# A change to a kernel

A Trainium2 kernel in Tile for eight cores. Each change is traced through the code before it is run; then its result is given, and at the end why.

## The reference

~~~python
import numpy as np
import jax
import jax.numpy as jnp
def _softmax(x, axis=-1):
    return jax.nn.softmax(x, axis=axis)
def _gelu(x):
    return jax.nn.gelu(x, approximate=True)
def _silu(x):
    return jax.nn.silu(x)
def _sigmoid(x):
    return jax.nn.sigmoid(x)
def _layernorm(x, axis=-1, eps=1e-05):
    m = jnp.mean(x, axis=axis, keepdims=True)
    v = jnp.var(x, axis=axis, keepdims=True)
    return (x - m) / jnp.sqrt(v + eps)
def _scatter_add(tgt, idx, src, axis=0):
    return tgt.at[idx].add(src)
def _segment_sum(src, seg, n):
    return jax.ops.segment_sum(src, seg, n)
kernel_name = 'mk_adj_resnorm_d2_adj_r2_282e44'
def setup_float32(seed: int=0):
    np.random.seed(seed)
    _w = jnp.asarray
    def _rec_inputs():
        import jax
        import jax.numpy as jnp
        _gk = jax.random.key(0)
        x = -0.0002928 + 1 * jax.random.normal(jax.random.fold_in(_gk, 1), (8, 1024, 128), jnp.float32)
        _a = jax.random.bernoulli(jax.random.fold_in(_gk, 2), 0.00390625, (1024, 1024))
        _a = jnp.logical_or(_a, jnp.swapaxes(_a, -1, -2))
        _a = jnp.logical_or(_a, jnp.eye(1024, dtype=bool))
        _af = _a.astype(jnp.float32)
        _af = _af * jax.random.uniform(jax.random.fold_in(_gk, 3), (1024, 1024), jnp.float32, 0.05, 1)
        adj = _af
        return (x, adj)
    x, adj = _rec_inputs()
    def _L0_gnn_setup():
        import jax, jax.numpy as jnp
        import numpy as np
        N = 2048
        NFEAT, NHID, NCLASS = (128, 256, 128)
        B = 4
        def _slconv(x, adj, S, W):
            support = jnp.einsum('bnf,fh->bnh', x, W)
            weighting = adj * S
            return jnp.einsum('nm,bmh->bnh', weighting, support)
        key = jax.random.key(0)
        ks = jax.random.split(key, 6)
        x = jax.random.normal(ks[0], (B, N, NFEAT), dtype=jnp.float32)
        adj = jax.random.uniform(ks[1], (N, N), dtype=jnp.float32)
        S = jnp.ones((N, N), dtype=jnp.float32)
        W1 = jax.random.normal(ks[2], (NFEAT, NHID), dtype=jnp.float32) / np.sqrt(NFEAT)
        W2 = jax.random.normal(ks[3], (NHID, 2 * NHID), dtype=jnp.float32) / np.sqrt(NHID)
        W3 = jax.random.normal(ks[4], (2 * NHID, NCLASS), dtype=jnp.float32) / np.sqrt(2 * NHID)
        return {'x': x, 'adj': adj, 'S': S, 'W1': W1, 'W2': W2, 'W3': W3}
    _L0_gnn_all = _L0_gnn_setup()
    _L0_gnn_in = {k: v for k, v in _L0_gnn_all.items() if k in ('W1', 'W2', 'W3')}
    del _L0_gnn_all
    def _L1_gnn_setup():
        import jax, jax.numpy as jnp
        import numpy as np
        B, T, D, H = (64, 1024, 128, 128)
        MAX_SKIP = 4
        def _lstm_last(Wih, Whh, bih, bhh, xs):
            N, _, Hd = xs.shape
            bias = bih + bhh
            def step(carry, x_t):
                h, c = carry
                g = x_t @ Wih.T + h @ Whh.T + bias
                i, f, gg, o = jnp.split(g, 4, axis=-1)
                c = jax.nn.sigmoid(f) * c + jax.nn.sigmoid(i) * jnp.tanh(gg)
                h = jax.nn.sigmoid(o) * jnp.tanh(c)
                return ((h, c), None)
            init = (jnp.zeros((N, Hd), xs.dtype), jnp.zeros((N, Hd), xs.dtype))
            (h_last, _), _ = jax.lax.scan(step, init, jnp.swapaxes(xs, 0, 1))
            return h_last
        key = jax.random.key(0)
        ks = jax.random.split(key, 8)
        s = 0.05
        x = jax.random.normal(ks[0], (B, T, D), jnp.float32)
        adj = jax.random.uniform(ks[1], (T, T), jnp.float32) / T
        Wg0 = jax.random.normal(ks[2], (D, H), jnp.float32) * s
        bg0 = jnp.zeros((H,), jnp.float32)
        Wg1 = jax.random.normal(ks[3], (H, H), jnp.float32) * s
        bg1 = jnp.zeros((H,), jnp.float32)
        Wih = jax.random.normal(ks[4], (MAX_SKIP, 4 * H, H), jnp.float32) * s
        Whh = jax.random.normal(ks[5], (MAX_SKIP, 4 * H, H), jnp.float32) * s
        bih = jax.random.normal(ks[6], (MAX_SKIP, 4 * H), jnp.float32) * s
        bhh = jax.random.normal(ks[7], (MAX_SKIP, 4 * H), jnp.float32) * s
        return dict(x=x, adj=adj, Wg0=Wg0, bg0=bg0, Wg1=Wg1, bg1=bg1, Wih=Wih, Whh=Whh, bih=bih, bhh=bhh)
    _L1_gnn_all = _L1_gnn_setup()
    _L1_gnn_in = {k: v for k, v in _L1_gnn_all.items() if k in ('Wg0', 'bg0', 'Wg1', 'bg1', 'Wih', 'Whh', 'bih', 'bhh')}
    del _L1_gnn_all
    return {'x': x, 'adj': adj, 'L0_gnn_W1': _L0_gnn_in['W1'], 'L0_gnn_W2': _L0_gnn_in['W2'], 'L0_gnn_W3': _L0_gnn_in['W3'], 'L1_gnn_Wg0': _L1_gnn_in['Wg0'], 'L1_gnn_bg0': _L1_gnn_in['bg0'], 'L1_gnn_Wg1': _L1_gnn_in['Wg1'], 'L1_gnn_bg1': _L1_gnn_in['bg1'], 'L1_gnn_Wih': _L1_gnn_in['Wih'], 'L1_gnn_Whh': _L1_gnn_in['Whh'], 'L1_gnn_bih': _L1_gnn_in['bih'], 'L1_gnn_bhh': _L1_gnn_in['bhh']}
def reference_float32(x, adj, L0_gnn_W1, L0_gnn_W2, L0_gnn_W3, L1_gnn_Wg0, L1_gnn_bg0, L1_gnn_Wg1, L1_gnn_bg1, L1_gnn_Wih, L1_gnn_Whh, L1_gnn_bih, L1_gnn_bhh):
    import jax
    import jax.numpy as jnp
    def _L0_gnn_ref(x, adj, S, W1, W2, W3):
        import jax, jax.numpy as jnp
        import numpy as np
        N = 2048
        NFEAT, NHID, NCLASS = (128, 256, 128)
        B = 4
        def _slconv(x, adj, S, W):
            support = jnp.einsum('bnf,fh->bnh', x, W)
            weighting = adj * S
            return jnp.einsum('nm,bmh->bnh', weighting, support)
        h = jax.nn.relu(_slconv(x, adj, S, W1))
        h = jax.nn.relu(_slconv(h, adj, S, W2))
        return _slconv(h, adj, S, W3)
    def _L1_gnn_ref(x, adj, Wg0, bg0, Wg1, bg1, Wih, Whh, bih, bhh):
        import jax, jax.numpy as jnp
        import numpy as np
        B, T, D, H = (64, 1024, 128, 128)
        MAX_SKIP = 4
        def _lstm_last(Wih, Whh, bih, bhh, xs):
            N, _, Hd = xs.shape
            bias = bih + bhh
            def step(carry, x_t):
                h, c = carry
                g = x_t @ Wih.T + h @ Whh.T + bias
                i, f, gg, o = jnp.split(g, 4, axis=-1)
                c = jax.nn.sigmoid(f) * c + jax.nn.sigmoid(i) * jnp.tanh(gg)
                h = jax.nn.sigmoid(o) * jnp.tanh(c)
                return ((h, c), None)
            init = (jnp.zeros((N, Hd), xs.dtype), jnp.zeros((N, Hd), xs.dtype))
            (h_last, _), _ = jax.lax.scan(step, init, jnp.swapaxes(xs, 0, 1))
            return h_last
        h = jax.nn.relu(jnp.einsum('ts,bsh->bth', adj, x @ Wg0 + bg0))
        h = jax.nn.relu(jnp.einsum('ts,bsh->bth', adj, h @ Wg1 + bg1))
        Bv, Tv, Hd = h.shape
        for p in range(1, MAX_SKIP + 1):
            nw = Tv // p
            wins = h[:, :nw * p, :].reshape(Bv * nw, p, Hd)
            last = _lstm_last(Wih[p - 1], Whh[p - 1], bih[p - 1], bhh[p - 1], wins)
            idx = jnp.arange(nw) * p + (p - 1)
            h = h.at[:, idx, :].set(last.reshape(Bv, nw, Hd))
        return h
    x = _layernorm(x + _L0_gnn_ref(x, adj, adj, L0_gnn_W1, L0_gnn_W2, L0_gnn_W3), axis=-1)
    x = _layernorm(x + _L1_gnn_ref(x, adj, L1_gnn_Wg0, L1_gnn_bg0, L1_gnn_Wg1, L1_gnn_bg1, L1_gnn_Wih, L1_gnn_Whh, L1_gnn_bih, L1_gnn_bhh), axis=-1)
    return x
_drawn_inputs = setup_float32
def setup_float32(seed=0):
    import zlib
    import numpy as np
    out = dict(_drawn_inputs(seed))
    spreads = {'L1_gnn_bg0': (0.0, 0.1), 'L1_gnn_bg1': (0.0, 0.487)}
    factors = {'L1_gnn_Whh': 8.0, 'L1_gnn_bih': 3.003, 'L1_gnn_bhh': 3.059}
    for name, (base, spread) in spreads.items():
        noise = np.random.default_rng([zlib.crc32(name.encode()), seed]).standard_normal(out[name].shape)
        drawn = base * np.exp(spread * noise) if base else spread * noise
        out[name] = jnp.asarray(drawn.astype(out[name].dtype))
    for name, factor in factors.items():
        out[name] = (out[name] * factor).astype(out[name].dtype)
    return out
def setup_inputs():
    return {k: jnp.asarray(v).astype(jnp.bfloat16) for k, v in setup_float32(0).items()}
def reference(**inputs):
    out = reference_float32(**{k: v.astype(jnp.float32) for k, v in inputs.items()})
    return jax.tree.map(lambda v: v.astype(jnp.bfloat16), out)
~~~

## The kernel

This version passes the check below.

~~~python
from contextlib import ExitStack
import concourse.bass as bass
import concourse.tile as tile
from concourse import mybir
from concourse.replica_groups import get_cc_xor_peer_info
ENG = mybir.EngineType
BF = mybir.dt.bfloat16
F32 = mybir.dt.float32
ACT = mybir.ActivationFunctionType
ALU = mybir.AluOpType
PSUM = bass.MemoryType.PSUM
P = 128
EPS = 1e-5
STREAMS = ((0, 384), (384, 768), (768, 1024))
GATES = (1, 0, 3, 2)
def input_shard_spec():
    return {"x": (("core_a", "core_b", "hbm"), None, None)}
def kernel(tc, ins, outs):
    nc = tc.nc
    out = outs[0]
    x, adj = ins["x"], ins["adj"]
    with (
        tc.tile_pool(name="const", bufs=1) as const,
        tc.tile_pool(name="work", bufs=2) as work,
        tc.tile_pool(name="cell", bufs=4) as cell,
    ):
        ones = const.tile([P, 512], BF, name="ones")
        nc.vector.memset(ones[:], 1.0)
        xs = const.tile([P, 8, P], BF, name="xs")
        nc.scalar.dma_start(out=xs[:], in_=x[0].rearrange("(t p) f -> p t f", p=P))
        w1 = const.tile([P, 256], BF, name="w1")
        nc.scalar.dma_start(out=w1[:], in_=ins["L0_gnn_W1"][:, :])
        at = const.tile([P, 8, 1024], BF, name="at")
        wt = const.tile([P, 8, 1024], BF, name="wt")
        for nt in range(8):
            nc.sync.dma_start_transpose(
                out=at[:, :, nt * P:(nt + 1) * P], in_=adj[nt * P:(nt + 1) * P, :]
            )
        w2 = const.tile([P, 2, 512], BF, name="w2")
        nc.sync.dma_start(out=w2[:], in_=ins["L0_gnn_W2"].rearrange("(k p) h -> p k h", p=P))
        w3 = const.tile([P, 4, P], BF, name="w3")
        nc.sync.dma_start(out=w3[:], in_=ins["L0_gnn_W3"].rearrange("(k p) h -> p k h", p=P))
        wg = []
        for l in range(2):
            t = const.tile([P, P], BF, name=f"wg{l}")
            nc.sync.dma_start(out=t[:], in_=ins[f"L1_gnn_Wg{l}"][:, :])
            wg.append(t)
        bg0 = const.tile([P, P], BF, name="bg0")
        nc.sync.dma_start(out=bg0[:], in_=ins["L1_gnn_bg0"].rearrange("(o h) -> o h", o=1).to_broadcast([P, P]))
        bg1_all = const.tile([P, P], BF, name="bg1_all")
        nc.sync.dma_start(out=bg1_all[:], in_=ins["L1_gnn_bg1"].rearrange("(o h) -> o h", o=1).to_broadcast([P, P]))
        wihT = const.tile([P, 1, 2048], BF, name="wihT")
        whhT = const.tile([P, 1, 1536], BF, name="whhT")
        nc.sync.dma_start_transpose(out=wihT[:], in_=ins["L1_gnn_Wih"].rearrange("s g h -> (s g) h"))
        nc.sync.dma_start_transpose(out=whhT[:], in_=ins["L1_gnn_Whh"][1:4].rearrange("s g h -> (s g) h"))
        bias = const.tile([P, 2048], BF, name="bias")
        nc.gpsimd.memset(bias[:], 0.0)
        nc.sync.dma_start(out=bias[0:1, :], in_=ins["L1_gnn_bih"].rearrange("(o s) g -> o (s g)", o=1))
        nc.sync.dma_start(out=bias[1:2, :], in_=ins["L1_gnn_bhh"].rearrange("(o s) g -> o (s g)", o=1))
        mhalf = const.tile([P, 8], F32, name="mhalf")
        nc.vector.memset(mhalf[:], -0.5)
        frac = const.tile([P, 1], BF, name="frac")
        nc.vector.memset(frac[:], 1.0 / P)
        ident = const.tile([P, P], BF, name="ident")
        nc.gpsimd.memset(ident[:], 1.0)
        nc.gpsimd.affine_select(
            out=ident[:], in_=ident[:], pattern=[[-1, P]], base=0, channel_multiplier=1,
            compare_op=ALU.is_equal, fill=0.0,
        )
        warm = work.tile([P, 1], BF, name="warm")
        nc.scalar.activation(warm[:], ones[:, 0:1], ACT.Sigmoid)
        early = const.tile([P, 2, 2, P], BF, name="early")
        late = const.tile([P, 3, 2, P], BF, name="late")
        mine = [early[:], late[:, 0], late[:, 1], late[:, 2]]
        every = [const.tile([P, 8, 2, 2, P], BF, name="every0")]
        every += [const.tile([P, 8, 2, P], BF, name=f"every{i}") for i in range(1, 4)]
        def centered(t, k, name):
            s = work.tile([P, k], F32, name="s" + name)
            for i in range(0, k, 2):
                nc.vector.tensor_reduce(
                    out=s[:, i:i + 2], in_=t[:, i:i + 2, :], axis=mybir.AxisListType.X, op=ALU.add, negate=True
                )
            nc.vector.tensor_scalar_mul(out=s[:], in0=s[:], scalar1=1.0 / P)
            c = const.tile([P, k, P], BF, name="c" + name)
            nc.gpsimd.tensor_tensor(
                out=c[:], in0=t[:], in1=s[:].rearrange("p (k o) -> p k o", o=1).to_broadcast([P, k, P]), op=ALU.add
            )
            return c
        yb = const.tile([P, 1024], BF, name="yb")
        sq = const.tile([P, 1024], BF, name="sq")
        u0 = const.tile([P, 8, P], BF, name="u0")
        rstd = const.tile([P, 8], F32, name="rstd")
        toss = const.tile([P, 2], F32, name="toss")
        h0T = const.tile([P, 1024], BF, name="h0T")
        u1 = const.tile([P, 8, P], BF, name="u1")
        x1T = const.tile([P, 1024], BF, name="x1T")
        epst = const.tile([P, 1], F32, name="epst")
        nc.vector.memset(epst[:], EPS)
        cmat = const.tile([P, P + 1], BF, name="cmat")
        nc.gpsimd.memset(cmat[:, P:], 1.0 / P)
        nc.gpsimd.tensor_scalar(out=cmat[:, :P], in0=ident[:], scalar1=1.0 / P, scalar2=None, op0=ALU.subtract)
        H = const.tile([P, 1024], BF, name="H")
        last = const.tile([P, 256], BF, name="last")
        psum = ExitStack()
        banks = psum.enter_context(tc.tile_pool(name="banks", bufs=8, space=PSUM))
        if True:
            free = [banks.tile([P, 512], F32, name="bank") for _ in range(8)]
            a2p = [[free.pop(0) for nh in range(2)] for c in range(2)]
            def mm():
                free.append(free.pop(0))
                return free[-1]
            def take():
                return free.pop(0)
            ps = mm()
            for i in range(8):
                nc.tensor.matmul(ps[:], lhsT=ones[:, :P], rhs=ones[:], start=True, stop=True)
            h1 = const.tile([P, 8, 256], BF, name="h1")
            def layer2(i):
                for nh in range(i // 4 + 1):
                    hi = min(i + 1, nh * 4 + 4)
                    for c in range(2):
                        nc.tensor.matmul(
                            a2p[c][nh][:, :hi * P - nh * 512], lhsT=h1[:, i, c * P:(c + 1) * P],
                            rhs=wt[:, i, nh * 512:hi * P], start=i == nh * 4, stop=i == 7, skip_group_check=True,
                        )
                    if nh == i // 4:
                        for mt in range(i):
                            for c in range(2):
                                nc.tensor.matmul(
                                    a2p[c][nh][:, i * P - nh * 512:(i + 1) * P - nh * 512],
                                    lhsT=h1[:, mt, c * P:(c + 1) * P], rhs=wt[:, mt, i * P:(i + 1) * P],
                                    start=False, stop=False, skip_group_check=True,
                                )
            manual = ExitStack()
            manual.enter_context(tc.manual_schedule(engines={ENG.PE, ENG.Activation, ENG.DVE, ENG.Pool, ENG.SP}))
            a1s = [None] * 8
            def layer1(nt):
                ns = slice(nt * P, (nt + 1) * P)
                nc.vector.tensor_tensor(out=wt[:, :, ns], in0=at[:, :, ns], in1=at[:, :, ns], op=ALU.mult)
                ps = mm()
                for mt in range(8):
                    nc.tensor.matmul(ps[:, :P], lhsT=xs[:, mt, :], rhs=wt[:, mt, ns], start=mt == 0, stop=mt == 7)
                a1s[nt] = work.tile([P, P], BF, name="a1")
                nc.scalar.activation(a1s[nt][:], ps[:, :P], ACT.Copy)
            def expand1(nt):
                ps = mm()
                nc.tensor.matmul(ps[:, :256], lhsT=a1s[nt][:], rhs=w1[:], start=True, stop=True)
                nc.scalar.activation(h1[:, nt, :], ps[:, :256], ACT.Relu)
            xT = const.tile([P, 512], BF, name="xT")
            xcT = const.tile([P, 512], BF, name="xcT")
            def turn():
                ps = mm()
                for mt in range(4):
                    nc.tensor.matmul(ps[:, mt * P:(mt + 1) * P], lhsT=xs[:, mt, :], rhs=ident[:], start=True, stop=True)
                nc.scalar.activation(xT[:], ps[:], ACT.Copy)
            def center():
                ps = mm()
                nc.tensor.matmul(ps[:], lhsT=cmat[:, :P], rhs=xT[:], start=True, stop=True)
                nc.scalar.activation(xcT[:], ps[:], ACT.Copy)
            for nt in range(8):
                layer1(nt)
                if nt == 0:
                    turn()
                if nt:
                    expand1(nt - 1)
                if nt == 1:
                    center()
                if nt > 1:
                    layer2(nt - 2)
            expand1(7)
            layer2(6)
            layer2(7)
            xc = centered(xs[:, 4:8, :], 4, "x")
            w3c = centered(w3, 4, "w")
            s3 = const.tile([P, 8, P], BF, name="s3")
            a2 = const.tile([P, 2, 1024], BF, name="a2")
            h2 = const.tile([P, 4, 1024], BF, name="h2")
            def evac_relu(eng, out, ps):
                if eng:
                    nc.vector.tensor_scalar_max(out=out, in0=ps, scalar1=0.0)
                else:
                    nc.scalar.activation(out, ps, ACT.Relu)
            def evac(eng, out, ps):
                if eng:
                    nc.vector.tensor_copy(out=out, in_=ps)
                else:
                    nc.scalar.activation(out, ps, ACT.Copy)
            def hidden(nh, hcs):
                ns = slice(nh * 512, nh * 512 + 512)
                for hc in hcs:
                    ps = mm()
                    for k in range(2):
                        nc.tensor.matmul(ps[:], lhsT=w2[:, k, hc * P:(hc + 1) * P], rhs=a2[:, k, ns], start=k == 0, stop=k == 1)
                    evac_relu(hc % 2, h2[:, hc, ns], ps[:])
            def support(nh):
                ps = mm()
                for q in range(4):
                    nt = nh * 4 + q
                    for k in range(4):
                        nc.tensor.matmul(
                            ps[:, q * P:(q + 1) * P], lhsT=h2[:, k, nt * P:(nt + 1) * P], rhs=w3c[:, k, :],
                            start=k == 0, stop=k == 3,
                        )
                evac(1 - nh, s3[:, nh * 4:nh * 4 + 4, :], ps[:].rearrange("p (a b) -> p a b", a=4))
            def aggregate(pt, lhs, w, lo, hi, mts, start=False):
                for mt in mts:
                    nc.tensor.matmul(
                        pt, lhsT=lhs[:, mt, :], rhs=w[:, mt, lo:hi], start=start and mt == 0, stop=mt == 7,
                        skip_group_check=True,
                    )
            for nh in range(2):
                for c in range(2):
                    evac(c, a2[:, c, nh * 512:nh * 512 + 512], a2p[c][nh][:])
            free += [t for pair in a2p for t in pair]
            hidden(0, range(4))
            hidden(1, range(4))
            support(0)
            support(1)
            nc.scalar.activation(toss[:, 0:1], s3[:, 4, 0:1], ACT.Sqrt, bias=epst[:], scale=0.0)
        yp = [None] * 4
        def third(nh, m0):
            for g in range(2):
                q = nh * 2 + g
                if m0 == 0:
                    yp[q] = mm()[:, :256]
                    for i in range(2 * nh):
                        nc.tensor.matmul(
                            yp[q][:, i * P:i * P + P], lhsT=xc[:, q * 2 + i - 4, :], rhs=ident[:], start=i == 0, stop=False,
                            skip_group_check=True,
                        )
                aggregate(yp[q], s3, wt, q * 256, q * 256 + 256, range(m0, m0 + 4), start=nh == 0)
        def squares(q):
            qs = slice(q * 256, q * 256 + 256)
            nc.scalar.activation(sq[:, qs], yp[q] if q > 1 else yb[:, qs], ACT.Square)
        def plain(eng, q):
            qs = slice(q * 256, q * 256 + 256)
            if q < 2:
                nc.vector.tensor_tensor(out=yb[:, qs], in0=yp[q], in1=xcT[:, qs], op=ALU.add)
            else:
                evac(eng, yb[:, qs], yp[q])
        def scale(nh):
            ts = slice(nh * 4, nh * 4 + 4)
            vp = mm()
            for q in range(4):
                lo = nh * 512 + q * P
                nc.tensor.matmul(vp[:, q:q + 1], lhsT=sq[:, lo:lo + P], rhs=frac[:], start=True, stop=True)
            nc.scalar.activation(rstd[:, ts], vp[:, :4], ACT.Sqrt, bias=epst[:])
            nc.vector.reciprocal(out=rstd[:, ts], in_=rstd[:, ts])
        def first_weights(nh):
            ps = mm()
            for q in range(4):
                lo = nh * 512 + q * P
                nc.tensor.matmul(ps[:, q * P:(q + 1) * P], lhsT=yb[:, lo:lo + P], rhs=wg[0][:], start=True, stop=True)
            for q in range(4):
                nt = nh * 4 + q
                nc.vector.scalar_tensor_tensor(
                    out=u0[:, nt, :], in0=ps[:, q * P:(q + 1) * P], scalar=rstd[:, nt:nt + 1], in1=bg0[:],
                    op0=ALU.mult, op1=ALU.add,
                )
        row = nc.dram_tensor("rstd_row", [1024], F32)
        rstd_all = const.tile([P, 1024], F32, name="rstd_all")
        def residual():
            nc.sync.dma_start(out=row[:].rearrange("(t p) -> p t", p=P), in_=rstd[:])
            nc.sync.dma_start(out=rstd_all[:], in_=row[:].rearrange("(o n) -> o n", o=1).to_broadcast([P, 1024]))
            nc.gpsimd.tensor_tensor(out=x1T[:], in0=yb[:], in1=rstd_all[:], op=ALU.mult)
        third(0, 0)
        third(0, 4)
        plain(1, 0)
        squares(0)
        plain(1, 1)
        squares(1)
        third(1, 0)
        scale(0)
        first_weights(0)
        third(1, 4)
        squares(2)
        squares(3)
        plain(0, 2)
        plain(1, 3)
        hp = [None] * 4
        def first(nh, m0, m1):
            for mt in range(m0, m1):
                for g in range(2):
                    q = nh * 2 + g
                    if mt == 0:
                        hp[q] = mm()[:, :256]
                    aggregate(hp[q], u0, at, q * 256, q * 256 + 256, (mt,), start=True)
        up = [None] * 4
        def rectify(nh):
            for g in range(2):
                q = nh * 2 + g
                evac_relu(g, h0T[:, q * 256:q * 256 + 256], hp[q])
        def second_weights(nh):
            for g in range(2):
                q = nh * 2 + g
                up[q] = mm()
                for i in range(2):
                    nt = q * 2 + i
                    nc.tensor.matmul(
                        up[q][:, i * P:i * P + P], lhsT=h0T[:, nt * P:(nt + 1) * P], rhs=wg[1][:], start=True, stop=True
                    )
                nc.vector.tensor_tensor(
                    out=u1[:, q * 2:q * 2 + 2, :], in0=up[q][:, :256].rearrange("p (a b) -> p a b", a=2),
                    in1=bg1_all[:].rearrange("p (o h) -> p o h", o=1).to_broadcast([P, 2, P]), op=ALU.add,
                )
        first(0, 0, 4)
        scale(1)
        first_weights(1)
        residual()
        nc.scalar.activation(toss[:, 1:2], rstd[:, 4:5], ACT.Sigmoid)
        first(1, 0, 4)
        first(0, 4, 8)
        rectify(0)
        first(1, 4, 7)
        second_weights(0)
        first(1, 7, 8)
        rectify(1)
        sp = [None] * 3
        def second(i, m0):
            lo, hi = STREAMS[i]
            if m0 == 0:
                sp[i] = take() if i == 2 else mm()
            aggregate(sp[i][:, :hi - lo], u1, at, lo, hi, range(m0, m0 + 4), start=m0 == 0)
        def settle(i, eng):
            lo, hi = STREAMS[i]
            evac_relu(eng, H[:, lo:hi], sp[i][:, :hi - lo])
        slots = [(1, 0, q * 256, 256, {}) for q in range(4)]
        for p in (2, 3, 4):
            parts = STREAMS if p > 2 else [(q * 256, q * 256 + 256) for q in range(4)]
            states = [{} for _ in parts]
            slots += [(p, t, lo // p, hi // p - lo // p, st) for t in range(p) for (lo, hi), st in zip(parts, states)]
        last_slot = len(slots) - 1
        gate = [None] * len(slots)
        held = [None] * len(slots)
        tmp = [{} for _ in slots]
        def columns(i):
            p, t, w0, nw, _ = slots[i]
            return H[:, p * w0 + t:p * w0 + t + p * (nw - 1) + 1:p]
        def biases(i, first=True):
            p, t, w0, nw, _ = slots[i]
            if p == 1:
                held[i] = pair = [take() for _ in range(2)]
                view = pair[0].rearrange("p (a b) -> p a b", a=2)
                gate[i] = ([None, view[:, 0, :], view[:, 1, :], pair[1][:, :256]], view)
            else:
                held[i] = [take()]
                view = held[i][0].rearrange("p (a b) -> p a b", a=4)[:, :, :nw]
                gate[i] = ([view[:, s, :] for s in range(4)], view[:, 0 if t else 1:3, :])
            if first:
                for s in (0, 1, 2, 3)[t == 0:]:
                    bias_of(i, s)
        def bias_of(i, s):
            p, t, w0, nw, _ = slots[i]
            col = (p - 1) * 512 + GATES[s] * P
            nc.tensor.matmul(
                gate[i][0][s], lhsT=bias[:, col:col + P], rhs=ones[:, :nw], start=s == (t == 0) or (p == 1 and s == 3),
                stop=False, skip_group_check=True,
            )
        def inputs(i):
            p, t, w0, nw, _ = slots[i]
            late = held[i] is None
            if late:
                biases(i, False)
            for s in (0, 1, 2, 3)[t == 0:]:
                if late:
                    bias_of(i, s)
                col = (p - 1) * 512 + GATES[s] * P
                nc.tensor.matmul(
                    gate[i][0][s], lhsT=wihT[:, 0, col:col + P], rhs=columns(i), start=False, stop=t == 0,
                    skip_group_check=True,
                )
        def carried(i):
            p, t, w0, nw, st = slots[i]
            if t:
                for s in range(4):
                    col = (p - 2) * 512 + GATES[s] * P
                    nc.tensor.matmul(
                        gate[i][0][s], lhsT=whhT[:, 0, col:col + P], rhs=st["h"], start=False, stop=True,
                        skip_group_check=True,
                    )
        PARTED = 3
        def gates(i, before=None):
            p, t, w0, nw, _ = slots[i]
            sg = tmp[i]["sg"] = cell.tile([P, 3, 256], BF, name="sg")
            gg = tmp[i]["gg"] = cell.tile([P, 256], BF, name="gg")
            first = 0 if t else 1
            most = 2 if p >= PARTED else 3
            nc.scalar.activation(sg[:, first:most, :nw], gate[i][1][:, :most - first, :], ACT.Sigmoid)
            if before is not None:
                squash(before)
            nc.scalar.activation(gg[:, :nw], gate[i][0][3], ACT.Tanh)
            if most == 3:
                free.extend(held[i])
        def output_gate(i):
            p, t, w0, nw, _ = slots[i]
            if p >= PARTED:
                nc.scalar.activation(tmp[i]["sg"][:, 2, :nw], gate[i][0][2], ACT.Sigmoid)
                free.extend(held[i])
        def products(i):
            p, t, w0, nw, st = slots[i]
            sg, gg = tmp[i]["sg"], tmp[i]["gg"]
            c = tmp[i]["c"] = cell.tile([P, 256], BF, name="c")
            if t:
                fc = tmp[i]["fc"] = cell.tile([P, 256], BF, name="fc")
                ig = tmp[i]["ig"] = cell.tile([P, 256], BF, name="ig")
                nc.vector.tensor_tensor(out=fc[:, :nw], in0=sg[:, 0, :nw], in1=st["c"], op=ALU.mult)
                nc.vector.tensor_tensor(out=ig[:, :nw], in0=sg[:, 1, :nw], in1=gg[:, :nw], op=ALU.mult)
            else:
                nc.vector.tensor_tensor(out=c[:, :nw], in0=sg[:, 1, :nw], in1=gg[:, :nw], op=ALU.mult)
            st["c"] = c[:, :nw]
        def total(i):
            p, t, w0, nw, st = slots[i]
            if t:
                fc, ig = tmp[i]["fc"], tmp[i]["ig"]
                nc.vector.tensor_tensor(out=tmp[i]["c"][:, :nw], in0=fc[:, :nw], in1=ig[:, :nw], op=ALU.add)
        def squash(i):
            nw = slots[i][3]
            tmp[i]["tc"] = cell.tile([P, 256], BF, name="tc_")
            nc.scalar.activation(tmp[i]["tc"][:, :nw], tmp[i]["c"][:, :nw], ACT.Tanh)
        def output(i):
            p, t, w0, nw, st = slots[i]
            if t < p - 1:
                h = cell.tile([P, 256], BF, name="h")
                st["h"] = dst = h[:, :nw]
            else:
                dst = last[:, w0:w0 + nw] if p == 4 else columns(i)
            nc.vector.tensor_tensor(out=dst, in0=tmp[i]["sg"][:, 2, :nw], in1=tmp[i]["tc"][:, :nw], op=ALU.mult)
        zs, msq, fin, mvs = [None] * 3, [None] * 3, [None] * 6, [None] * 6
        def group(t, g):
            v = t[:].rearrange("p (a j q) -> p a q j", a=2, q=4)
            return v[:, :, 2, :] if g == 2 else v[:, g, 0:2, :]
        def quads(t, half):
            return t[:, half * 512:half * 512 + 512].rearrange("p (j q) -> p q j", q=4)
        def add_first(g):
            zs[g] = z = cell.tile([P, 2, 2, P], BF, name="z")
            nc.gpsimd.tensor_tensor(out=z[:, 0], in0=group(H, g), in1=group(x1T, g), op=ALU.add)
        def square_first(g):
            z = zs[g]
            nc.gpsimd.tensor_tensor(out=z[:, 1], in0=z[:, 0], in1=z[:, 0], op=ALU.mult)
        PARTS = ((0, 0), (96, 0), (160, 32))
        def spans(g):
            return [(w, 96) for w, _ in PARTS] if g == 2 else [(0, P), (P, P)]
        def rows_first(g):
            z = zs[g][:, 0].rearrange("p b c -> p (b c)")
            fin[g] = take()
            for r, (w, k) in enumerate(spans(g)):
                nc.tensor.matmul(
                    fin[g][:k, r * (P + 1):(r + 1) * (P + 1)], lhsT=z[:, w:w + k], rhs=cmat[:], start=True, stop=True
                )
        def squares_first(g):
            z = zs[g][:, 1].rearrange("p b c -> p (b c)")
            msq[g] = take() if g == 2 else fin[g][:, 500:]
            for r, (w, k) in enumerate(spans(g)):
                nc.tensor.matmul(
                    msq[g][:k, r:r + 1], lhsT=z[:, w:w + k], rhs=cmat[:, P:], start=True, stop=True
                )
        def row_view(g):
            return fin[g][:, :3 * (P + 1)].rearrange("p (r c) -> p r c", r=3)
        def variance_first(g):
            mvs[g] = cell.tile([P, 4], F32, name="mv")
            k, n = (96, 3) if g == 2 else (P, 2)
            mv, mean = mvs[g][:k, :n], row_view(g)[:k, :n, P]
            nc.vector.tensor_copy(out=mv, in_=mean)
            yield
            nc.vector.tensor_tensor(out=mv, in0=mv, in1=mean, op=ALU.mult)
            yield
            nc.vector.scalar_tensor_tensor(
                out=mv, in0=msq[g][:k, :n], scalar=EPS, in1=mv, op0=ALU.add, op1=ALU.subtract
            )
            yield
        def power(i, k):
            mv = mvs[i][:P if i < 2 else 96, :k]
            nc.gpsimd.tensor_tensor(out=mv, in0=mv, in1=mhalf[:P if i < 2 else 96, :k], op=ALU.pow)
        def scale_first(g):
            nc.vector.tensor_tensor(
                out=early[:, g], in0=row_view(g)[:, 0:2, :P],
                in1=mvs[g][:, :2].rearrange("p (a o) -> p a o", o=1).to_broadcast([P, 2, P]), op=ALU.mult,
            )
            free.append(fin[g])
        def scale_third(last_part):
            if last_part:
                nc.scalar.activation(late[:96, 2, 0, :], row_view(2)[:96, 2, :P], ACT.Copy, scale=mvs[2][:96, 2:3])
            else:
                nc.vector.tensor_tensor(
                    out=late[:96, 0:2, 0, :], in0=row_view(2)[:96, 0:2, :P],
                    in1=mvs[2][:96, :2].rearrange("p (a o) -> p a o", o=1).to_broadcast([96, 2, P]), op=ALU.mult,
                )
        def prepare(k):
            fin[3 + k] = take()
            nc.vector.memset(fin[3 + k][:96, P:P + 1], (P * EPS) ** 0.5)
        def rows_last(k):
            w, ps = PARTS[k][0], fin[3 + k]
            nc.tensor.matmul(ps[:96, :P], lhsT=x1T[:, 4 * w + 3:4 * (w + 96):4], rhs=cmat[:, :P], start=True, stop=False)
            nc.tensor.matmul(ps[:96, :P], lhsT=last[:, w:w + 96], rhs=cmat[:, :P], start=False, stop=True)
        def variance_last(k):
            mvs[3 + k] = cell.tile([P, 4], F32, name="mv")
            sq = cell.tile([P, P + 1], BF, name="sq")
            nc.scalar.activation(
                sq[:96], fin[3 + k][:96, :P + 1], ACT.Square, scale=P ** -0.5, accum_out=mvs[3 + k][:96, 0:1]
            )
        def scale_last(k):
            nc.vector.tensor_scalar_mul(out=late[:96, k, 1, :], in0=fin[3 + k][:96, :P], scalar1=mvs[3 + k][:96, 0:1])
        def late_piece(k, lo, hi):
            w = PARTS[k][0]
            to = out.rearrange("r (w q) f -> w r q f", q=4)[w + lo:w + hi, :, 2:4]
            return late[lo:hi, k], every[1 + k][lo:hi], to
        def early_piece(half):
            return early[:, half], every[0][:, :, half], early_out[half]
        early_out = [out[:, h * 512:h * 512 + 512].rearrange("r (w q) f -> w r q f", q=4)[:, :, 0:2] for h in range(2)]
        PIECES = [early_piece(0), early_piece(1), late_piece(0, 0, 48), late_piece(0, 48, 96),
                  late_piece(1, 0, 48), late_piece(1, 48, 96), late_piece(2, 32, 96)]
        LOCAL = len(PIECES)
        def keep_early():
            nc.sync.dma_start(out=out[0].rearrange("(h w q) f -> w h q f", h=2, q=4)[:, :, 0:2], in_=early[:])
        def keep_late():
            nc.sync.dma_start(
                out=out[0, :768].rearrange("(k w q) f -> w k q f", k=2, q=4)[:, :, 2:4], in_=late[:96, 0:2]
            )
        def fetch(n):
            _, there, to = PIECES[n]
            cc.wait_inc(cc.sems[n], 80, acquire=[there[:, 1:8]])
            nc.sync.dma_start(out=to[:, 1:8], in_=there[:, 1:8])
        def send(pieces, engines=(ENG.Pool,), then=None):
            for arm in tc.SwitchCoreId(list(engines)):
                rk = arm.logical % 8
                if rk == 0:
                    if 0 in pieces:
                        cc.wait_entry_barrier(synchronizes=[t[:] for t in every])
                    if then:
                        then()
                    continue
                peer = get_cc_xor_peer_info(arm.logical, rk, node_id_4=arm.node_id_4)
                for n in pieces:
                    here, there, _ = PIECES[n]
                    cc.remote_dma(
                        there[:, rk], here, remote_sem=cc.sems[n], pid=peer.peer_pid,
                        routing_id=peer.peer_routing_id, dma_engine_mask=peer.peer_dma_mask, local_sem=cc.sems[LOCAL],
                    )
                if len(PIECES) - 1 in pieces:
                    cc.wait_inc(
                        cc.sems[LOCAL], len(PIECES) * bin(peer.peer_dma_mask).count("1"),
                        acquire_for_writing=[early[:], late[:]], block_collective=True,
                    )
        def fetch_late():
            for n in (2, 3, 4, 5, 6):
                fetch(n)
            nc.sync.dma_start(out=PIECES[6][2][:, 0], in_=PIECES[6][0])
        biases(0)
        second(0, 0)
        second_weights(1)
        second(1, 0)
        second(0, 4)
        settle(0, 1)
        second(1, 4)
        settle(1, 0)
        inputs(0)
        inputs(1)
        inputs(2)
        second(2, 0)
        v = [variance_first(g) for g in range(3)]
        final = ExitStack()
        order = [0, 1, 2, 4, 5, 3, 6, 8, 7] + list(range(9, len(slots)))
        sooner = {10: [12, 13, 14], 11: [15], 12: [16, 17], 19: [21, 22, 23], 20: [24], 21: [25, 26]}
        behind = {1: [4], 2: [5], 4: [3], 5: [6], 3: [8, 9], 6: [7], 8: [10], 7: [11],
                  10: [12], 11: [13], 12: [14], 13: [15], 14: [16, 17], 15: [18], 16: [19], 17: [20],
                  19: [21], 20: [22], 21: [23], 22: [24], 23: [25, 26], 24: [27], 25: [28], 27: [29, 30], 28: [31],
                  29: [32]}
        first = (8, 19)
        between = ()
        ready = set()
        def carry(i):
            if i not in ready:
                ready.add(i)
                carried(i)
        for n, i in enumerate(order):
            carry(i)
            gates(i, order[n - 1] if i in between else None)
            products(i)
            if i == 31:
                next(v[2])
                power(2, 3)
            if i == last_slot:
                rows_last(0)
            vs = {24: v[0], 26: v[1], 30: v[2]}.get(i)
            if i:
                if i not in between:
                    squash(order[n - 1])
                output_gate(i)
                if i == last_slot:
                    variance_last(0)
                    power(3, 1)
                if vs:
                    next(vs)
                if i in first:
                    total(i)
                output(order[n - 1])
                if vs and i < 30:
                    next(vs)
            if i not in first:
                total(i)
            if i == 2:
                settle(2, 1)
                free.extend(sp[2:])
            if i == 30:
                next(vs)
                carry(order[n + 1])
                squares_first(2)
            elif vs:
                next(vs)
            if i == 27:
                scale_first(0)
            if i == 28:
                scale_first(1)
            if i in (30, 31):
                prepare(i - 30)
                if i == 31:
                    prepare(2)
            if i in behind:
                carry(order[n + 1])
            for j in sooner.get(i, ()):
                biases(j)
            for j in behind.get(i, ()):
                inputs(j)
            if i == 1:
                second(2, 4)
            if i == 20:
                cc = final.enter_context(
                    tc.collective(replica_groups=[list(range(8))], shared_outs=[t[:] for t in every], sems=8)
                )
                add_first(0)
                square_first(0)
            if i == 21:
                add_first(1)
                square_first(1)
            if i == 23:
                rows_first(0)
                squares_first(0)
            if i == 24:
                power(0, 2)
                rows_first(1)
            if i == 25:
                squares_first(1)
            if i == 26:
                power(1, 2)
            if i == 26:
                add_first(2)
            if i == 27:
                send([0], (ENG.Pool, ENG.SP), lambda: fetch(0))
            if i == 27:
                square_first(2)
            if i == 28:
                keep_early()
                send([1], (ENG.Pool, ENG.SP), lambda: fetch(1))
            if i == 29:
                rows_first(2)
            if i == 32:
                rows_last(1)
        squash(last_slot)
        variance_last(1)
        power(4, 1)
        scale_third(False)
        output(last_slot)
        rows_last(2)
        scale_third(True)
        scale_last(0)
        send([2, 3])
        variance_last(2)
        power(5, 1)
        scale_last(1)
        keep_late()
        send([4, 5])
        scale_last(2)
        send([6], (ENG.Pool, ENG.SP), fetch_late)
        final.close()
        manual.close()
        psum.close()
~~~

## The check

Each version is built for the chip and then run in the instruction-level simulator with its race detector on. The run must end, and the outputs must be finite and agree with the reference within bounds. A version can fail by a data race, a semaphore race, a deadlock, NaN or inf, wrong values, a read of memory that it has not written, or a refusal by the build. The simulator fills memory that was never written with NaN and refuses most reads of bytes that still belong to an earlier tile. Tile gives a tile its slot at its first write; tiles of one tag take their slots in the order in which the code first writes them, while other ready work may be reordered; a deadlock over slots is found when the kernel is built. The race detector takes semaphore waits and drains, with what follows from them, as order. Queue order serves between TensorE's matmuls and transposes, except in the row-tile case below; on another engine it does not order a compute instruction's write after an earlier compute instruction's read, whatever the distance. It also counts as data races, when nothing orders them, two engines on one PSUM bank and 32-partition quadrant, reads included; two matmuls from different row tiles of one tiling mode into one bank and quadrant; and two Pool instructions in which different Q7 cores both read or both write the same 16 partitions, the cores being counted from each operand's start partition. A wait on an engine's compute instruction covers its earlier compute instructions. Most reads of SBUF or PSUM bytes last written under another tensor's name are refused, padding included.

## Change 1, to the kernel above

~~~diff
--- before.py
+++ after.py
@@ -561,7 +561,7 @@
         final = ExitStack()
         order = [0, 1, 2, 4, 5, 3, 6, 8, 7] + list(range(9, len(slots)))
         sooner = {10: [12, 13, 14], 11: [15], 12: [16, 17], 19: [21, 22, 23], 20: [24], 21: [25, 26]}
-        behind = {1: [4], 2: [5], 4: [3], 5: [6], 3: [8, 9], 6: [7], 8: [10], 7: [11],
+        behind = {1: [4], 2: [5], 4: [3], 5: [6], 3: [8], 6: [9, 7], 8: [10], 7: [11],
                   10: [12], 11: [13], 12: [14], 13: [15], 14: [16, 17], 15: [18], 16: [19], 17: [20],
                   19: [21], 20: [22], 21: [23], 22: [24], 23: [25, 26], 24: [27], 25: [28], 27: [29, 30], 28: [31],
                   29: [32]}
~~~

### Trace

1. The diff has one hunk, in the `behind` dictionary.
   - `3: [8, 9]` becomes `3: [8]`, and `6: [7]` becomes `6: [9, 7]`.
   - The call `inputs(9)` therefore moves from the trip `i == 3` to the trip `i == 6`, ahead of `inputs(7)`.
   - It touches one PSUM bank taken from `free`, reads of `H`, `wihT`, `bias` and `ones`, and the TensorE order. No shape, tag, pool or semaphore number changes.

2. Slot numbers. p=1 gives slots 0..3. p=2 gives 4..7 (t=0) and 8..11 (t=1). p=3 gives 12..20 and p=4 gives 21..32. Slot 9 is (2, 1, 128, 128, st), sharing `st` with slot 5. The order is 0, 1, 2, 4, 5, 3, 6, 8, 7, 9, 10, and so on. Trip n=5 is slot 3, n=6 is slot 6, n=7 is slot 8, n=8 is slot 7 and n=9 is slot 9.

3. Is `gate[9]` filled before its first use?
   - `carried(9)` uses `gate[i][0][s]`. It is first called by `carry(order[n + 1])` when `i == 7` at n=8, as 7 is a key of `behind`.
   - `inputs(9)` now runs at n=6, two trips earlier. `gates(9)` follows at n=9.
   - At n=6, `carry(order[n + 1])` is `carry(8)`. It needs `gate[8]`, still made at n=5 by `3: [8]`.
   - At n=5 the same line is `carry(6)`, which has t=0 and emits nothing.
   No None is indexed.

4. Does the later read of `H` see the same values?
   - `columns(9)` is `H[:, 257:512:2]`. Slot 1 writes columns 256..511 by `output(order[n - 1])` at n=2.
   - The next writer of those odd columns is slot 9 itself, at n=10, because t=1 equals p-1.
   - Between n=5 and n=6 the outputs are slot 5, which goes to a `cell` tile, at n=5, and slot 3, which writes 768..1023, at n=6. Neither touches 257..511.
   The value is the same. The later write by slot 9 depends on its own gates and hence on this matmul.

5. Could `free` run empty, or hand out a bank still in use? The count is 8 before `biases(0)`. Slots 0, 1 and 2 take six banks and `second(2, 0)` takes one, leaving 1.
   - i=0: frees 2, count 3.
   - i=1: frees 2, takes one for slot 4, count 4.
   - i=2: frees 2 and `sp[2]`, takes one for slot 5, count 6.
   - i=4: frees 1, takes two for slot 3, count 5.
   - i=5: frees 1, takes one for slot 6, count 5.
   - i=3: frees 2, count 7. It now takes one for slot 8, count 6; formerly two, count 5.
   - i=6: frees 1, count 7. It now takes two, count 5; formerly one, count 5.
   The list never runs short.

6. Which physical banks result? Call the head of the list at i=3 A, B, C. Formerly slots 8 and 9 took A and B, and slot 7 took C at i=6. Frees append at the tail through `free.extend(held[i])`. Now slot 8 takes A, then slot 9 takes B and slot 7 takes C, because 9 precedes 7 in `[9, 7]`. The assignment is identical, and so is the list afterwards. Later takes, down to `fin` and `msq`, keep their banks.

7. Are slot 9's accumulation flags still right? With `held[9]` None, `late` is true. `bias_of(9, 0)` has `start` true because `s == (t == 0)` is 0 == 0, and the other three have it false. The Trainium skill (PSUM) states that the first matmul clears bits over the whole bank and that flagless ones then overwrite or add. Bank B has no other open group: the matmuls of slots 7 and 8 and of `carried(8)` go to C and A. The four 128-column regions close with `carried(9)`.

8. Can the fixed TensorE order now cycle? At n=6 TensorE has `carried(8)`, then slot 9's matmuls, then slot 7's.
   - `carried(8)` needs h of slot 4, written by `output(4)` at n=4.
   - Slot 9 needs bank B, released by reads already emitted, and `H` from n=2.
   - Slot 7 needs `H[:, 768:1024:2]` from `output(3)`, emitted earlier in the same trip.
   Every wait points back in program order, so no cycle forms.

9. Is any bank shared with another engine without order? B's earlier readers precede the new matmuls, and the automatic dependency tracking on the same tile supplies the wait. `gates(9)` reads B after `carried(9)`. The `cell` tiles are written in the same order as before, so slot reuse there does not change.

10. The change moves one group of eight matmuls by one trip, with its data and bank unchanged. The riskiest new access is slot 9's write into B ahead of slot 7's into C. It closes on `return free.pop(0)` with the order `[9, 7]`, and on `carry(9)` at i=7 coming later. No fault was found, so the forecast is a pass.

Verdict before the run: it passes the check (chance of passing: 96 in 100).

### Result

The version passed the check.

## Why change 1 passed

A near version gave wrong values:

~~~text
AssertionError: relative error 4.880451e-02 > 2e-2
assert 0.048804513407120845 < 0.02
~~~

From that version to this one:

~~~diff
--- before.py
+++ after.py
@@ -560,7 +560,7 @@
         v = [variance_first(g) for g in range(3)]
         final = ExitStack()
-        order = [0, 1, 2, 4, 5, 6, 3, 8, 7] + list(range(9, len(slots)))
+        order = [0, 1, 2, 4, 5, 3, 6, 8, 7] + list(range(9, len(slots)))
         sooner = {10: [12, 13, 14], 11: [15], 12: [16, 17], 19: [21, 22, 23], 20: [24], 21: [25, 26]}
-        behind = {1: [4], 2: [5], 4: [3], 5: [6], 6: [8], 3: [7, 9], 8: [10], 7: [11],
+        behind = {1: [4], 2: [5], 4: [3], 5: [6], 3: [8], 6: [9, 7], 8: [10], 7: [11],
                   10: [12], 11: [13], 12: [14], 13: [15], 14: [16, 17], 15: [18], 16: [19], 17: [20],
                   19: [21], 20: [22], 21: [23], 22: [24], 23: [25, 26], 24: [27], 25: [28], 27: [29, 30], 28: [31],
~~~

The rule comes from the code. A slot's `inputs(j)` must be emitted after each earlier pass's `output` that writes the columns of `H` it reads, because a read emitted earlier takes the older contents.

In each trip after the first, `output(order[n - 1])` precedes `for j in behind.get(i, ()):`. The change moves `inputs(9)` one trip later, to i=6. Slot 9 reads `H[:, 257:512:2]`, which slot 1 wrote at n=2. The next writer of those columns is slot 9 itself, at n=10, so the operand is unchanged.

The most exposed neighbour is slot 7. It reads even columns of 768..1023, which slot 3 writes. With `5, 3, 6` in `order`, `output(3)` runs in the trip of slot 6, ahead of `6: [9, 7]`. The pops give slots 8, 9 and 7 the same banks as before.

The near version had `5, 6, 3` in `order` and `3: [7, 9]` in `behind`. There `inputs(7)` was emitted in slot 3's own trip, while `output(3)` came one trip later, under slot 8. Slot 7 thus read the values `settle(2, 1)` had left, before the p=1 pass replaced them. Dependency tracking protects the emitted order, so this appears as finite wrong values. The message gives only the relative error, 4.880451e-02, and its bound, 2e-2, and names no line. That slot 7 is the source follows from the code.

The trace in hindsight. The forecast was right. Step 4 decided it for the moved call: slot 9's columns have no writer between the old and new places. Step 8 closed the neighbouring risk with "`output(3)`, emitted earlier in the same trip", the very order the near version lacks. The last step instead ranked the write into bank B as riskiest, though step 6 had already shown that assignment to be identical. Recounted: one bank remains before i=0, then 3, 4, 6, 5, 5, 6 and 5, as step 5 has it, and eight matmuls move. The result settles the doubts over banks and cycles in the simulator; nothing was run on a chip.

To carry over. When a hand-written schedule moves an `inputs` call or reorders slots, check for each moved or neighbouring slot that the `output` writing its columns of `H` is emitted first; automatic dependencies keep the emitted order, even a wrong one.
